# Pre-norm latent attention, then windowed attention layers with a gated MLP

A Trainium2 kernel in Tile, and a series of changes to it. Each change is traced through the code, then its result is given.

`mla` computes the latent attention and `local` the two windowed-attention and MLP layers; both record verdicts, and `general_mla` with the other general code runs only under `tc.If(taken > 0)`. `local` loops over `windows + LAG` steps. In each step it works on several windows at different distances: `qk` and `v` on the current one, `transposes` two back, `scores` three back, `values` four back, `output` six back, with MLP pieces drawn from the generator `units`. In PSUM the pools `pair0`, `psum3`, `pair1` and `pacc3` take two banks each. `tc.manual_schedule` names PE, DVE, Activation and Pool, and the scheduler derives semaphore waits and slot reuse from the recorded reads and writes of each tile.

## The inputs

The reference program's inputs, by name, type and shape:

~~~text
L0_attn_x: float32 [8, 1024, 256]
L0_attn_W_kv_down: float32 [256, 128]
L0_attn_W_k_up: float32 [128, 256]
L0_attn_W_v_up: float32 [128, 256]
L0_attn_W_q: float32 [256, 256]
L0_attn_W_q_rope: float32 [256, 32]
L0_attn_W_k_rope: float32 [128, 32]
L0_attn_W_o: float32 [256, 256]
L0_ffn_wqkv: float32 [2, 256, 1536]
L0_ffn_q_scale: float32 [2, 64]
L0_ffn_k_scale: float32 [2, 64]
L0_ffn_wo: float32 [2, 512, 256]
L0_ffn_ln_g: float32 [2, 256]
L0_ffn_ln_b: float32 [2, 256]
L0_ffn_w1: float32 [2, 256, 1364]
L0_ffn_b1: float32 [2, 1364]
L0_ffn_w2: float32 [2, 682, 256]
L0_ffn_b2: float32 [2, 256]
~~~

## The kernel

This version passes the check below. Parts that the changes do not touch are left out, as marked.

~~~python
import itertools
import math
from contextlib import ExitStack
import numpy as np
import concourse.bass as bass
import concourse.tile as tile
from concourse import mybir
from concourse._compat import with_exitstack
from concourse.masks import make_identity
F32 = mybir.dt.float32
AF = mybir.ActivationFunctionType
ALU = mybir.AluOpType
AX = mybir.AxisListType
PSUM = bass.MemoryType.PSUM
P = 128
D = 256
T = 1024
NT = T // P
EPS = 1e-5
MASKED = 1e30
TOP = 3e38
NH, HD, DR = 16, 16, 32
NPAIR = NH // 2
KD = HD + DR
VW = HD + 1
SCALE = 1.0 / math.sqrt(HD + DR)
QS = -SCALE
LOW, HIGH = 1e-30, 1e10
TURN = 1e17
DEPTH, HEADS, DH, WINDOW = 2, 8, 64, 128
INNER = HEADS * DH
HID = int(D * 4 * 2 / 3)
HCH = [(i, min(P, HID - i)) for i in range(0, HID, P)]
NHC = len(HCH)
CH = 512
NCH = T // CH
class Evacuate:
    def __init__(self, nc, pattern):
        self.nc, self.pattern, self.n = nc, pattern, 0
    def __call__(self, out, in_):
        to = self.pattern[self.n % len(self.pattern)]
        self.n += 1
        if to == "v":
            self.nc.vector.tensor_copy(out, in_)
        else:
            self.nc.scalar.copy(out, in_)
# ... lines 47 to 74 left out
):
    nc = tc.nc
    B = x.shape[0]
    const = ctx.enter_context(tc.tile_pool(name="const", bufs=1))
    dram = ctx.enter_context(tc.tile_pool(name="dram", bufs=1, space=bass.MemoryType.DRAM))
    ident = const.tile([P, P], F32, name="ident")
    make_identity(nc, ident)
    half = const.tile([P, 16], F32, name="half")
    nc.gpsimd.memset(half, -0.5)
    x2d = [dram.tile([P, NT, D], F32, tag=f"x2d{b}", name=f"x2d{b}") for b in range(B)]
    def rsqrt(out_, in_, n):
        nc.gpsimd.tensor_tensor(out_, in_, half[:, :n], ALU.pow)
    def norm_transposed(xt, dst, off, wide, tag, small, psum, evac, b):
        norm_some(xt, NT, dst, off, wide, tag, small, psum, evac, b)
    def norm_some(xt, n, dst, off, wide, tag, small, psum, evac, b):
        mv = small.tile([P, n, 2], F32, tag="mv", name=f"mv{b}")
        for t in range(n):
            st = small.tile([P, 6], F32, tag="bnst", name=f"bnst{b}_{t}")
            nc.vector.bn_stats(st, xt[:, t, :])
            nc.vector.bn_aggr(mv[:, t, :], st)
        ve = small.tile([P, n], F32, tag="ve", name=f"ve{b}")
        nc.vector.tensor_scalar(ve, mv[:, :, 1], EPS, None, ALU.add)
        rstd = small.tile([P, n], F32, tag="rstd", name=f"rstd{b}")
        rsqrt(rstd, ve, n)
        for g in range(n // 4):
            xn = wide.tile([P, 4, D], F32, tag=tag, name=f"xn{b}_{g}")
# ... lines 101 to 105 left out
            for c in range(2):
                ps = psum.tile([P, 512], F32, tag="mm", name=f"psn{b}_{g}_{c}")
# ... lines 108 to 110 left out
    def mla(ctx: ExitStack, verdict):
        wp = ctx.enter_context(tc.tile_pool(name="w_mla", bufs=1))
        p1 = ctx.enter_context(tc.tile_pool(name="p1", bufs=1))
        even = ctx.enter_context(tc.tile_pool(name="even", bufs=1))
        xp = ctx.enter_context(tc.tile_pool(name="x_mla", bufs=3))
        odd = ctx.enter_context(tc.tile_pool(name="odd", bufs=1))
        late = ctx.enter_context(tc.tile_pool(name="late", bufs=1))
        small = ctx.enter_context(tc.tile_pool(name="small1", bufs=2))
        pscore = ctx.enter_context(tc.tile_pool(name="pscore", bufs=2, space=PSUM))
        pacc = ctx.enter_context(tc.tile_pool(name="pacc", bufs=1, space=PSUM))
        psum = ctx.enter_context(tc.tile_pool(name="psum1", bufs=2, space=PSUM))
        of = (even, odd)
        on_v, on_a = Evacuate(nc, "v"), Evacuate(nc, "a")
        HALF = [slice(n * 512, (n + 1) * 512) for n in range(2)]
        def load_x(b):
            xt = xp.tile([P, NT, D], F32, tag="x", name=f"x{b}")
            for g in range(2):
                nc.sync.dma_start(
                    xt[:, 4 * g : 4 * g + 4, :],
                    x[b, g * 512 : (g + 1) * 512].rearrange("(t p) d -> p t d", p=P),
                )
            return xt
        def times(out, w, rhs, start, stop):
            nc.tensor.matmul(out, w, rhs, start=start, stop=stop)
        def flip(out, t):
            nc.tensor.transpose(out, t, ident)
        first = load_x(0)
        wkvd = wp.tile([P, 2, P], F32, name="wkvd")
        nc.scalar.dma_start(wkvd, W_kv_down.rearrange("(c p) d -> p c d", p=P))
        wqrope = wp.tile([P, 2, DR], F32, name="wqrope")
        wkrope = wp.tile([P, DR], F32, name="wkrope")
        nc.scalar.dma_start(wqrope, W_q_rope.rearrange("(c p) d -> p c d", p=P))
        nc.scalar.dma_start(wkrope, W_k_rope)
        tab = wp.tile([P, 2, T], F32, name="tab")
        nc.scalar.dma_start(tab, rope_tab)
        wqnat = wp.tile([P, 2, D], F32, name="wqnat")
        nc.sync.dma_start(wqnat, W_q.rearrange("(c p) d -> p c d", p=P))
        wknat = wp.tile([P, D], F32, name="wknat")
        nc.sync.dma_start(wknat, W_k_up)
        wv = wp.tile([P, D], F32, name="wv")
        nc.sync.dma_start(wv, W_v_up)
        wout = late.tile([P, 2, D], F32, name="wout")
        nc.sync.dma_start(wout, W_o.rearrange("(c p) d -> p c d", p=P))
        wqr = wp.tile([P, 2, P], F32, name="wqr")
        wkr = wp.tile([P, 1, P], F32, name="wkr")
        HR = DR // 2
# ... lines 157 to 161 left out
        wq = wp.tile([P, 2, 2, 4, 2, HD], F32, name="wq")
        wk = wp.tile([P, 2, 4, 2, HD], F32, name="wk")
        mask = wp.tile([P, 2], F32, name="mask")
# ... lines 165 to 178 left out
        for i in range(2):
            t = of[i].tile([P, NT, NH * VW + 32 - VW], F32, name=f"v{i}")
# ... lines 181 to 183 left out
        ers = [late.tile([P, 1280 + 2048 * c], F32, name=f"er{c}") for c in range(2)]
        most = wp.tile([P, B * 12], F32, name="most")
        least = wp.tile([P, B * 12], F32, name="least")
        class Batch:
            def __init__(self, b):
                self.b = b
                self.sums = {}
            def load(self):
                self.x = load_x(self.b) if self.b else first
            def statistics(self, n, part):
                b = self.b
                if part == 0:
                    if n == 0:
                        self.found = []
                    self.mv = small.tile([P, 4, 2], F32, tag="mv", name=f"mv{b}_{n}")
                mv = self.mv
                st = small.tile([P, 2, 6], F32, tag="bnst", name=f"bnst{b}_{n}_{part}")
# ... lines 201 to 206 left out
                ve = small.tile([P, 4], F32, tag="ve", name=f"ve{b}_{n}")
                nc.vector.tensor_scalar(ve, mv[:, :, 1], EPS, None, ALU.add)
                rstd = small.tile([P, 4], F32, tag="rstd", name=f"rstd{b}_{n}")
                rsqrt(rstd, ve, 4)
                self.found.append((mv, rstd))
            def normalise(self, n, part):
                mv, rstd = self.found[n]
                if part == 0:
                    if n == 0:
                        self.xn = []
                    self.xn.append(p1.tile([P, 4, D], F32, tag="xn", name=f"xn{self.b}_{n}", bufs=3))
# ... lines 218 to 223 left out
            def turn(self, n):
                if n == 0:
                    self.xnT = p1.tile([P, 2, T], F32, tag="xnT", name=f"xnT{self.b}")
                for c in range(2):
                    ps = psum.tile([P, 512], F32, tag="mm", name=f"psn{self.b}_{n}_{c}")
                    for i in range(4):
                        flip(ps[:, i * P : (i + 1) * P], self.xn[n][:, i, c * P : (c + 1) * P])
                    on_a(self.xnT[:, c, HALF[n]], ps)
            def dense(self, name, ws, rhs, n, c):
                if c == 0:
                    self.sums[name, n] = psum.tile([P, 512], F32, tag="mm", name=f"{name}{self.b}_{n}")
                ps = self.sums[name, n]
                times(ps, ws[c], rhs[c][:, HALF[n]], c == 0, c == len(ws) - 1)
                return self.sums.pop((name, n)) if c == len(ws) - 1 else None
            def down(self, n, c):
                if n == c == 0:
                    self.xnc = [self.xnT[:, 0, :], self.xnT[:, 1, :]]
                    self.ckvT = p1.tile([P, T], F32, tag="ckvT", name=f"ckvT{self.b}")
                ps = self.dense("psc", [wkvd[:, 0, :], wkvd[:, 1, :]], self.xnc, n, c)
                if ps is not None:
                    on_a(self.ckvT[:, HALF[n]], ps)
            def rope_q(self, n, c):
                if n == c == 0:
                    self.rq = p1.tile([P, T], F32, tag="rq", name=f"rq{self.b}")
                ps = self.dense("psrq", [wqr[:, 0, :], wqr[:, 1, :]], self.xnc, n, c)
                if ps is not None:
                    nc.vector.tensor_tensor(self.rq[:, HALF[n]], ps, tab[:, 0, HALF[n]], ALU.mult)
            def rope_k(self, n):
                if n == 0:
                    self.rk = p1.tile([P, T], F32, tag="rk", name=f"rk{self.b}")
                ps = self.dense("psrk", [wkr[:, 0, :]], [self.ckvT], n, 0)
                nc.vector.tensor_tensor(self.rk[:, HALF[n]], ps, tab[:, 1, HALF[n]], ALU.mult)
            def query(self, m, n, c):
                if m == 0 and n == 1 and c == 0:
                    self.q = of[self.b % 2].tile([P, 2, T], F32, tag="q", name=f"q{self.b}")
                ps = self.dense(f"psq{m}_", [wq[:, 0, m, :], wq[:, 1, m, :]], self.xnc, n, c)
                if ps is not None:
                    on_a(self.q[:, m, HALF[n]], ps)
            def keys(self, m, n):
                if n == 0:
                    if m == 0:
                        self.k = []
                    for e in range(2):
                        g = 2 * m + e
                        self.k.append(of[self.b % 2].tile([P, T], F32, tag=f"k{g}", name=f"k{self.b}_{g}"))
# ... lines 269 to 273 left out
            def value(self, g):
                self.v = vs[self.b % 2]
                ps = psum.tile([P, 512], F32, tag="mm", name=f"psv{self.b}_{g}")
                for i in range(2):
                    t = 2 * g + i
                    times(ps[:, i * D : (i + 1) * D], self.ckvT[:, t * P : (t + 1) * P], wv, True, True)
                on_v(
                    self.v[:, 2 * g : 2 * g + 2, : NH * VW].rearrange("p a (h d) -> p a h d", h=NH)[..., :HD],
                    ps.rearrange("p (a h d) -> p a h d", a=2, h=NH),
                )
            def block(self, c, kb):
                q0 = max(c * 512, kb * P)
                w = (c + 1) * 512 - q0
                at = 0
                for i in list(range(4 * c + 1)) + [4 * c + 1, 4 * c + 3, 4 * c + 2]:
                    if i == kb:
                        break
                    at += (c + 1) * 512 - max(c * 512, i * P)
                return q0, w, ers[c][:, at : at + w]
            def rotary(self, c, kb):
                q0, w, er = self.block(c, kb)
                ps = psum.tile([P, 512], F32, tag="mm", name=f"psR{self.b}_{c}_{kb}")
# ... lines 296 to 304 left out
            def start(self):
                b = self.b
                self.onat = late.tile([P, NT, NH, HD], F32, tag="onat", name=f"onat{b}")
                self.rs = small.tile([P, NT, NH], F32, tag="rs", name=f"rs{b}")
                self.acc = {}
            def scores(self, key, parts):
                two = [pscore.tile([P, 2, 512], F32, tag="sc", name=f"sc{self.b}_{key}_{i}") for i in range(2)]
# ... lines 312 to 322 left out
                for i, sc in enumerate(two):
                    pt = late.tile([P, 2, 512], F32, tag="pt", name=f"pt{self.b}_{key}_{i}", bufs=6)
                    nc.scalar.activation(pt, sc, AF.Exp, scale=SCALE)
                    pts.append(pt)
                return pts
            def turned(self, parts, pts):
                c, g, kb = parts[0]
                _, w, er = self.block(c, kb)
                if len(parts) == 2 and parts[1][1] == g:
                    er = ers[c][:, sum(512 for i in range(4 * c + 1)) :][:, :512]
                    w = 512
                er = er.unsqueeze(1)
                for pt in pts:
                    t = pt.rearrange("p j (s w) -> p (j s) w", w=w)
                    nc.vector.tensor_tensor(t, t, er.to_broadcast([P, 1024 // w, w]), ALU.mult)
            def values(self, parts, pts):
                lo, ended = 0, []
                for c, g, kb in parts:
                    q0, w, _ = self.block(c, kb)
                    if kb == 0:
                        self.acc[g] = pacc.tile([P, 512], F32, tag=f"acc{g % 2}", name=f"acc{self.b}_{c}_{g}")
# ... lines 344 to 351 left out
                    if kb == 4 * c + 3:
                        oT = late.tile([P, 512], F32, tag="oaT", name=f"oaT{self.b}_{c}_{g}", bufs=2)
# ... lines 354 to 356 left out
            def finished(self, c, g, oT):
                ps = psum.tile([P, 4, 4, 32], F32, tag="mm", name=f"pst{self.b}_{c}_{g}")
                for i in range(4):
                    flip(ps[:, i].rearrange("p h d -> p (h d)"), oT[:, i * P : (i + 1) * P])
                r = self.rs[:, 4 * c : 4 * c + 4, 4 * g : 4 * g + 4]
                nc.vector.reciprocal(r, ps[:, :, :, HD])
                nc.vector.tensor_tensor(
                    self.onat[:, 4 * c : 4 * c + 4, 4 * g : 4 * g + 4, :], ps[:, :, :, :HD],
                    r.unsqueeze(3).to_broadcast([P, 4, 4, HD]), ALU.mult,
                )
            def out_turn(self, t):
# ... lines 368 to 371 left out
                ps = psum.tile([P, 4, P], F32, tag="mm", name=f"pso{self.b}_{t}")
# ... lines 373 to 375 left out
                self.oTs[t] = late.tile([P, 4, P], F32, tag="oT", name=f"oT{self.b}_{t}", bufs=2)
                on_a(self.oTs[t], ps)
            def out_add(self, t, i):
                if i == 0:
                    self.adds[t] = psum.tile([P, 2, D], F32, tag="mm", name=f"psx{self.b}_{t}")
# ... lines 381 to 389 left out
        def at(step, who, name, *args):
            beside.setdefault(step, []).append((who, name, args))
# ... lines 392 to 431 left out
        def do(b, step, only=(-1, 0, 1)):
            for who, name, args in beside.get(step, []):
                if who in only and 0 <= b + who < B:
                    getattr(batches[b + who], name)(*args)
# ... lines 436 to 444 left out
        E = mybir.EngineType
# ... lines 446 to 465 left out
        ok = small.tile([P, 2, B * 12], F32, tag="okr", name="okr", bufs=1)
# ... lines 467 to 469 left out
    ST = CH // P
    NF = HID // P
    FULL = NF * P
    REST = HID - FULL
    def local(ctx: ExitStack, verdict):
        wa = ctx.enter_context(tc.tile_pool(name="w_att", bufs=1))
        small = ctx.enter_context(tc.tile_pool(name="small3", bufs=4))
        px = ctx.enter_context(tc.tile_pool(name="l_x", bufs=3))
        pxT = ctx.enter_context(tc.tile_pool(name="l_xT", bufs=2))
        p1 = ctx.enter_context(tc.tile_pool(name="l1", bufs=1))
        p2 = ctx.enter_context(tc.tile_pool(name="l2", bufs=2))
        ppair = [ctx.enter_context(tc.tile_pool(name="pair0", bufs=1, space=PSUM))]
        psum = ctx.enter_context(tc.tile_pool(name="psum3", bufs=2, space=PSUM))
        ppair.append(ctx.enter_context(tc.tile_pool(name="pair1", bufs=1, space=PSUM)))
        pacc = ctx.enter_context(tc.tile_pool(name="pacc3", bufs=1, space=PSUM))
        evac = Evacuate(nc, "a")
        ones = p1.tile([P, 32], F32, name="ones_l")
        nc.gpsimd.memset(ones, 1.0)
        rest_hid = p1.tile([P, CH], F32, name="rest_hid")
        nc.gpsimd.memset(rest_hid, 0.0)
        nc.gpsimd.memset(rest_hid[32:64], 1.0)
        stats = p1.tile([P, 2, B * DEPTH * NT], F32, name="stats")
        xs = [dram.tile([P, NT, D], F32, tag=f"xs{b}", name=f"xs{b}") for b in range(B)]
        ys = [dram.tile([T + 1, D], F32, tag=f"y{i}", name=f"y{i}") for i in range(3)]
        spot = p1.tile([1, 2], F32, name="spot")
        nc.gpsimd.memset(spot, 0.0)
        zero = p1.tile([1, P], F32, name="zero")
# ... lines 497 to 499 left out
        H = DH // 2
        def load_attention(l):
            w = {}
            w["qkv"] = wa.tile([P, 2, 3 * INNER], F32, tag="qkv", name=f"l_qkv{l}")
            nc.sync.dma_start(w["qkv"], wqkv[l].rearrange("(c p) e -> p c e", p=P))
            for name, src in (("cos", xpos_cos), ("sin", xpos_sin)):
                w[name] = wa.tile([P, NT, 2, DH], F32, tag=name, name=f"l_{name}{l}")
                nc.scalar.dma_start(w[name], src)
                f = wa.tile([P, 2, DH], F32, tag=f"f{name}", name=f"l_f{name}{l}")
# ... lines 509 to 518 left out
        def load_o(l):
            w = wa.tile([P, 4, D], F32, tag="o", name=f"l_o{l}")
            for g in range(2):
                for j in range(4):
                    h = 4 * g + j
                    nc.sync.dma_start(
                        w[32 * j : 32 * j + 32, 2 * g : 2 * g + 2],
                        wo[l, h * DH : (h + 1) * DH].rearrange("(a p) e -> p a e", a=2),
                    )
            return w
        def load_mlp(l):
            w = {}
            w["1"] = wa.tile([P, 2, 2 * NF + 1, P], F32, tag="1", name=f"l_1{l}")
            w["b1"] = wa.tile([P, 2 * NF + 1], F32, tag="b1", name=f"l_b1{l}")
            w["2"] = wa.tile([P, NF + 1, D], F32, tag="2", name=f"l_2{l}")
            w["gain"] = wa.tile([P, 2], F32, tag="gain", name=f"l_g{l}")
            w["shift"] = wa.tile([P, 2], F32, tag="shift", name=f"l_s{l}")
# ... lines 536 to 565 left out
        def load_x2(b, n):
            xt = p1.tile([P, ST, D], F32, tag="x2", name=f"x2_{b}_{n}")
            nc.sync.dma_start(xt, x2d[b][:, ST * n : ST * n + ST])
            return xt
        def statistics(t, key):
            mv = small.tile([P, ST, 2], F32, tag="mv", name=f"mv{key}")
            for i in range(ST):
                st = small.tile([P, 6], F32, tag="bnst", name=f"bnst{key}_{i}")
                nc.vector.bn_stats(st, t[:, i, :])
                nc.vector.bn_aggr(mv[:, i, :], st)
            ve = small.tile([P, ST], F32, tag="ve", name=f"ve{key}")
            nc.vector.tensor_scalar(ve, mv[:, :, 1], EPS, None, ALU.add)
            rstd = small.tile([P, ST], F32, tag="rstd", name=f"rstd{key}")
            rsqrt(rstd, ve, ST)
            return mv, rstd
        def normalise(t, found):
            mv, rstd = found
            for i in range(ST):
                nc.vector.tensor_scalar(
                    t[:, i, :], t[:, i, :], mv[:, i, 0:1], rstd[:, i : i + 1], ALU.subtract, ALU.mult
                )
        def turn(dst, off, t, key, w=None):
            for c in range(2):
                ps = psum.tile([P, CH], F32, tag="mm", name=f"pst{key}_{c}")
# ... lines 590 to 598 left out
        def stream(b, l):
            xs_ = px.tile([P, NT, D], F32, tag="xs", name=f"xs{b}_{l}")
# ... lines 601 to 611 left out
            xT = pxT.tile([P, 2, T + 1], F32, tag="xT", name=f"xT{b}_{l}")
# ... lines 613 to 616 left out
        qT = p1.tile([P, 4, T], F32, name="qT")
        pairs = [pool.tile([P, 4, 2 * P], F32, name=f"pair{i}") for i, pool in enumerate(ppair)]
# ... lines 619 to 621 left out
        class Pass:
            def __init__(self, n, l, b, w, x_, xT):
                self.n, self.l, self.b, self.w, self.x_, self.xT = n, l, b, w, x_, xT
                self.y = ys[n % 3]
                self.hs, self.rot, self.vs, self.kTs, self.pts, self.oTs = {}, {}, {}, {}, {}, {}
            def key(self, i):
                return f"{self.b}_{self.l}_{i}"
            def left(self, i):
                return (self.xT[:, 0, 1 + i * P : 1 + (i + 1) * P], self.xT[:, 1, i * P : (i + 1) * P])
            def qk(self, i):
                key, w = self.key(i), self.w
                A, S = w["cos"], w["sin"]
# ... lines 634 to 640 left out
                sq = p1.tile([P, 2, HEADS, DH], F32, tag="sq", name=f"sq{key}")
                nc.scalar.activation(sq, qk, AF.Square)
                t1 = p1.tile([P, 2, HEADS, DH], F32, tag="t1", name=f"t1{key}", bufs=3)
                nc.vector.tensor_tensor(t1, qk, A[:, i].unsqueeze(2).to_broadcast([P, 2, HEADS, DH]), ALU.mult)
                t2 = p1.tile([P, 2, HEADS, DH], F32, tag="t2", name=f"t2{key}")
                for lo, hi in ((0, H), (H, 0)):
                    nc.vector.tensor_tensor(
                        t2[:, :, :, lo : lo + H], qk[:, :, :, hi : hi + H],
                        S[:, i, :, lo : lo + H].unsqueeze(2).to_broadcast([P, 2, HEADS, H]), ALU.mult,
                    )
                ss = small.tile([P, 2, HEADS], F32, tag="ss", name=f"ss{key}")
                nc.vector.tensor_reduce(ss, sq, AX.X, ALU.add)
                nc.vector.tensor_scalar(ss, ss, 1e-24, None, ALU.max)
                rn = small.tile([P, 2, HEADS], F32, tag="rn", name=f"rn{key}")
                rsqrt(rn.rearrange("p i h -> p (i h)"), ss.rearrange("p i h -> p (i h)"), 2 * HEADS)
# ... lines 656 to 658 left out
            def v(self, i):
                key = self.key(i)
                pv = psum.tile([P, INNER], F32, tag="mm", name=f"pv{key}")
                for c in range(2):
                    nc.tensor.matmul(
                        pv, self.left(i)[c], self.w["qkv"][:, c, 2 * INNER :], start=(c == 0), stop=(c == 1)
                    )
                self.vs[i] = p1.tile([P, INNER], F32, tag="v", name=f"v{key}", bufs=6)
                evac(self.vs[i], pv)
            def transposes(self, i, n):
                key = self.key(i)
                if n == 0:
                    dst = qT[:, :, i * P : (i + 1) * P]
                else:
                    dst = self.kTs[i] = p1.tile([P, 4, P], F32, tag="kT", name=f"kT{key}", bufs=2)
                ps = psum.tile([P, 4, P], F32, tag="mm", name=f"psq{key}_{n}")
                flat = self.rot[i][:, n].rearrange("p h d -> p (h d)")
                for c in range(4):
                    nc.tensor.transpose(ps[:, c, :], flat[:, c * P : (c + 1) * P], ident)
                evac(dst, ps)
                if n == 1:
                    del self.rot[i]
            def scores(self, i, g):
# ... lines 682 to 697 left out
                pt = p1.tile([P, 4, 2 * P], F32, tag="pt", name=f"pt{key}", bufs=5)
# ... lines 699 to 709 left out
            def values(self, i, turn):
                vs, pts = self.vs, self.pts
                if turn == 0:
                    self.o = pacc.tile([P, 2, 4, P], F32, tag="acc", name=f"o{self.key(i)}")
# ... lines 714 to 735 left out
            def divide(self, i):
                key, oTs, o = self.key(i), self.oTs, self.o
                s = o[:, :, 2, :]
                rs = p2.tile([P, 2, P], F32, tag="lrs", name=f"rs{key}")
                nc.vector.reciprocal(rs, s)
                if i % 2 == 0:
                    oTs[i // 2] = p2.tile([P, 4, 2 * P], F32, tag="oT", name=f"oT{key}")
# ... lines 743 to 749 left out
            def output(self, n):
                oT = self.oTs.pop(n)
                x_, y, key = self.x_, self.y, f"{self.b}_{self.l}"
                two = slice(2 * n, 2 * n + 2)
                ps = psum.tile([P, 2, D], F32, tag="mm", name=f"psw{key}_{n}")
                for i in range(2):
                    for c in range(4):
                        nc.tensor.matmul(
                            ps[:, i, :], oT[:, c, i * P : (i + 1) * P], self.w["o"][:, c, :],
                            start=(c == 0), stop=(c == 3),
                        )
                nc.vector.tensor_tensor(x_[:, two], ps, x_[:, two], ALU.add)
                rows = slice(2 * n * P, (2 * n + 2) * P)
                nc.sync.dma_start(y[rows, :P].rearrange("(t p) d -> p t d", p=P), x_[:, two, :P])
                rows = slice(2 * n * P + 1, (2 * n + 2) * P + 1)
                nc.sync.dma_start(y[rows, P:].rearrange("(t p) d -> p t d", p=P), x_[:, two, P:])
                m, o = divmod(2 * n + 2, ST)
                if o == 0:
                    self.hs[m - 1] = p2.tile([P, ST, D], F32, tag="h", name=f"h{key}_{m - 1}")
                    rows = slice((m - 1) * CH, m * CH)
                    nc.sync.dma_start(self.hs[m - 1], y[rows].rearrange("(t p) d -> p t d", p=P))
# ... lines 771 to 774 left out
        def look_at_chunk(k):
            if k < len(chunks):
                n, m = chunks[k]
                found[k] = statistics(made[n].hs[m], f"h{made[n].key(m)}")
        def norm_chunk(k):
            if k < len(chunks):
                n, m = chunks[k]
                normalise(made[n].hs[m], found.pop(k))
        def turn_chunk(k, w):
            if k < len(chunks):
                n, m = chunks[k]
                ds[k] = p2.tile([P, 2, CH], F32, tag="d", name=f"d{made[n].key(m)}")
                turn(ds[k], 0, made[n].hs.pop(m), f"h{made[n].key(m)}", w)
        def mlp():
# ... lines 789 to 795 left out
            for k, (q, n) in enumerate(chunks):
# ... lines 797 to 799 left out
                def up(i):
                    ps = psum.tile([P, CH], F32, tag="mm", name=f"ag{key}_{i}")
                    for c in range(2):
                        nc.tensor.matmul(ps, w["1"][:, c, i, :], d[:, c, :], start=(c == 0), stop=(c == 1))
                    return ps
                hid = p1.tile([P, NF, CH], F32, tag="hid", name=f"hid{key}")
                for i in range(NF):
                    gate = up(2 * i + 1)
                    a = up(2 * i)
                    ge = p2.tile([P, CH], F32, tag="ge", name=f"ge{key}_{i}")
# ... lines 810 to 815 left out
                ge = p2.tile([P, CH], F32, tag="ge", name=f"ge{key}_{NF}")
# ... lines 817 to 827 left out
                for g in range(ST // 2):
                    two = slice(ST * n + 2 * g, ST * n + 2 * g + 2)
                    ps = psum.tile([P, 2, D], F32, tag="mm", name=f"psy{key}_{g}")
# ... lines 831 to 852 left out
        LAG = 11
        windows = len(passes) * NT
        streams = {}
        def ahead(n):
            if n < len(passes):
                l, b = passes[n]
                if n not in streams:
                    streams[n] = stream(b, l)
                return next(streams[n])
# ... lines 862 to 867 left out
        next(units)
        def each(step, name, back, *args):
            j = step - back
            if 0 <= j < windows:
                n, i = divmod(j, NT)
                getattr(made[n], name)(i, *args)
        E = mybir.EngineType
        with tc.manual_schedule(engines={E.PE, E.DVE, E.Activation, E.Pool}):
            for step in range(windows + LAG):
                n, i = divmod(step, NT)
                if step < windows and i == 0:
                    l, b = passes[n]
                    if n and b == 0:
                        o = w["o"]
                        w = load_attention(l)
                        w["o"] = o
                    made[n] = Pass(n, l, b, w, *ready.pop(n))
                late = step < windows and n and i == 0 and b == 0
                attend = step < windows and not late
                end = windows + 2 <= step < windows + 4
                each(step, "transposes", 2, 0)
                each(step, "values", 4, 0)
                each(step, "scores", 3, 0)
                each(step, "transposes", 2, 1)
                if attend:
                    each(step, "qk", 0)
                else:
                    for _ in range(1 + end):
                        next(units, None)
                each(step, "scores", 3, 1)
                nc.scalar.activation(spot[:, 1:], spot[:, :1], AF.Gelu)
                each(step, "values", 4, 1)
                if attend:
                    each(step, "v", 0)
                    if step >= LAG:
                        next(units, None)
                j = step - 6
                if 0 <= j < windows and j % 2 == 0:
                    made[j // NT].output(j % NT // 2)
                elif 0 <= j < windows - 1 and (j + 1) % (B * NT) == 0:
                    w["o"] = load_o(passes[(j + 1) // NT][0])
                if step >= LAG - 2 and not end:
                    next(units, None)
                nc.scalar.activation(spot[:, 1:], spot[:, :1], AF.Exp)
                if late:
                    each(step, "qk", 0)
                    each(step, "v", 0)
                if i >= NT - 5 and step < windows:
                    got = ahead(n + 1)
                    if got:
                        ready[n + 1] = got
            for _ in units:
                pass
        ok = p1.tile([P, 2, B * DEPTH * NT], F32, name="okl")
        for m, top in enumerate((HIGH, 1 / LOW)):
            nc.vector.tensor_scalar(ok[:, m, :], stats[:, m, :], top, None, ALU.is_le)
        verdict.add(ok.rearrange("p m n -> p (m n)"), "local")
    def general_mla(ctx: ExitStack):
        wp = ctx.enter_context(tc.tile_pool(name="w_mla", bufs=1))
        xp = ctx.enter_context(tc.tile_pool(name="x_mla", bufs=2))
        p1 = ctx.enter_context(tc.tile_pool(name="p1", bufs=1))
        p2 = ctx.enter_context(tc.tile_pool(name="p2", bufs=2))
        small = ctx.enter_context(tc.tile_pool(name="small1", bufs=4))
        psum = ctx.enter_context(tc.tile_pool(name="psum1", bufs=3, space=PSUM))
        evac = Evacuate(nc, "va")
        def load_x(b):
            xt = xp.tile([P, NT, D], F32, tag="x", name=f"x{b}")
            for g in range(2):
                nc.sync.dma_start(
                    xt[:, 4 * g : 4 * g + 4, :],
                    x[b, g * 512 : (g + 1) * 512].rearrange("(t p) d -> p t d", p=P),
                )
            return xt
        xt = load_x(0)
        wkvd = wp.tile([P, 2, P], F32, name="wkvd")
        nc.sync.dma_start(wkvd, W_kv_down.rearrange("(c p) d -> p c d", p=P))
        wqa = wp.tile([P, 2, P], F32, name="wqa")
        wqb = wp.tile([P, 2, P], F32, name="wqb")
        wka = wp.tile([P, P], F32, name="wka")
        wkb = wp.tile([P, P], F32, name="wkb")
        wq = wp.tile([P, 2, NPAIR, P], F32, name="wq")
        wk = wp.tile([P, NPAIR, P], F32, name="wk")
        for t in (wqa, wqb, wka, wkb, wq, wk):
            nc.gpsimd.memset(t, 0.0)
        HR = DR // 2
# ... lines 953 to 974 left out
        cosT = wp.tile([P, T], F32, name="cosT")
        nc.sync.dma_start(cosT, rope_cos)
        sinT = wp.tile([P, T], F32, name="sinT")
        nc.sync.dma_start(sinT, rope_sin)
        wv = wp.tile([P, D], F32, name="wv")
        nc.sync.dma_start(wv, W_v_up)
        wout = wp.tile([P, 2, D], F32, name="wout")
        nc.sync.dma_start(wout, W_o.rearrange("(c p) d -> p c d", p=P))
        mask = wp.tile([P, T], F32, name="mask")
# ... lines 984 to 988 left out
        def rope(dst, wa, wb, rhs, scale, name):
            k = len(rhs)
            for n in range(2):
                cols = slice(n * 512, (n + 1) * 512)
                parts = []
                for w, tab, s in ((wa, cosT, "a"), (wb, sinT, "b")):
                    ps = psum.tile([P, 512], F32, tag="mm", name=f"ps{name}{s}{n}")
                    for c in range(k):
                        nc.tensor.matmul(ps, w[c], rhs[c][:, cols], start=(c == 0), stop=(c == k - 1))
                    r = p2.tile([P, 512], F32, tag=f"rope{s}", name=f"r{name}{s}{n}", bufs=1)
# ... lines 999 to 1001 left out
        for b in range(B):
            xnT = p2.tile([P, 2, T], F32, tag="xnT", name=f"xnT{b}")
            norm_transposed(xt, xnT, 0, p2, "xn", small, psum, evac, f"a{b}")
            ckvT = p2.tile([P, T], F32, tag="ckvT", name=f"ckvT{b}")
            for n in range(2):
                cols = slice(n * 512, (n + 1) * 512)
                ps = psum.tile([P, 512], F32, tag="mm", name=f"psc{b}_{n}")
# ... lines 1009 to 1011 left out
            rq = p2.tile([P, T], F32, tag="rq", name=f"rq{b}")
            rope(rq, [wqa[:, 0, :], wqa[:, 1, :]], [wqb[:, 0, :], wqb[:, 1, :]],
                 [xnT[:, 0, :], xnT[:, 1, :]], QS, f"q{b}_")
            rk = p2.tile([P, T], F32, tag="rk", name=f"rk{b}")
            rope(rk, [wka], [wkb], [ckvT], 1.0, f"k{b}_")
            v = p2.tile([P, NT, D], F32, tag="v", name=f"v{b}")
            for g in range(NT // 2):
                ps = psum.tile([P, 512], F32, tag="mm", name=f"psv{b}_{g}")
# ... lines 1020 to 1026 left out
            onat = p1.tile([P, NT, D], F32, tag="onat", name=f"onat{b}")
            for pr in range(NPAIR):
                qp = p2.tile([P, T], F32, tag="qp", name=f"qp{b}_{pr}")
                kp = p2.tile([P, T], F32, tag="kp", name=f"kp{b}_{pr}")
                for n in range(2):
                    cols = slice(n * 512, (n + 1) * 512)
                    ps = psum.tile([P, 512], F32, tag="mm", name=f"psk{b}_{pr}_{n}")
                    nc.tensor.matmul(ps, wk[:, pr, :], ckvT[:, cols], start=True, stop=True)
                    nc.vector.tensor_tensor(kp[:, cols], ps, rk[:, cols], ALU.add)
                    ps = psum.tile([P, 512], F32, tag="mm", name=f"psq{b}_{pr}_{n}")
# ... lines 1037 to 1041 left out
                acc = psum.tile([P, NT, 2, HD], F32, tag="acc", name=f"acc{b}_{pr}", bufs=1)
                sums = small.tile([P, NT, 2], F32, tag="sums", name=f"sums{b}_{pr}")
                for qt in range(NT):
                    nk = (qt + 1) * P
                    scs = []
                    for j in range(2):
                        rows = slice(64 * j, 64 * j + KD)
                        sc = psum.tile([P, T], F32, tag="big", name=f"sc{b}_{pr}_{qt}_{j}", bufs=2)
# ... lines 1050 to 1055 left out
                    for j, sc in enumerate(scs):
                        h = 2 * pr + j
                        key = f"{b}_{h}_{qt}"
                        pt = p2.tile([P, T], F32, tag="p", name=f"p{key}", bufs=3)
                        low = small.tile([P, 1], F32, tag="low", name=f"low{key}")
# ... lines 1061 to 1068 left out
                        for g0 in range(0, qt + 1, 4):
                            g1 = min(qt + 1, g0 + 4)
                            ps = psum.tile([P, 512], F32, tag="mm", name=f"pst{key}_{g0}")
# ... lines 1072 to 1076 left out
                            pT = p2.tile([P, 512], F32, tag="pT", name=f"pT{key}_{g0}", bufs=4)
# ... lines 1078 to 1083 left out
                rs = small.tile([P, NT, 2], F32, tag="rs", name=f"rs{b}_{pr}")
# ... lines 1085 to 1089 left out
            for t in range(NT):
                ps = psum.tile([P, 512], F32, tag="mm", name=f"pso{b}_{t}")
                for c in range(2):
                    nc.tensor.transpose(ps[:, c * P : (c + 1) * P], onat[:, t, c * P : (c + 1) * P], ident)
                oT = p2.tile([P, 2, P], F32, tag="oT", name=f"oT{b}_{t}")
                evac(oT.rearrange("p c t -> p (c t)"), ps[:, :D])
                ps = psum.tile([P, 512], F32, tag="mm", name=f"psx{b}_{t}")
# ... lines 1097 to 1102 left out
    def load_layer(l, wf):
        w = {}
        w["qkv"] = wf.tile([P, 2, 3 * INNER], F32, name=f"wqkv{l}")
        w["o"] = wf.tile([P, INNER // P, D], F32, name=f"wo{l}")
        w["1"] = wf.tile([P, 2, 2 * HID], F32, name=f"w1_{l}")
        w["2"] = wf.tile([P, NHC, D], F32, name=f"w2_{l}")
# ... lines 1109 to 1115 left out
        w["g"] = wf.tile([P, 2], F32, name=f"lng{l}")
        w["b"] = wf.tile([P, 2], F32, name=f"lnb{l}")
        w["b2"] = wf.tile([P, 2], F32, name=f"b2_{l}")
        w["b1"] = wf.tile([P, 2, NHC], F32, name=f"b1_{l}")
# ... lines 1120 to 1132 left out
    def load_tables(wf, tmp):
        raw = {}
        for name, src in (("cos", xpos_cos), ("sin", xpos_sin)):
            raw[name] = tmp.tile([P, NT, 2, DH], F32, name=f"x{name}")
            nc.sync.dma_start(raw[name], src)
        H = DH // 2
        for l in range(DEPTH):
            s = tmp.tile([P, 2, DH], F32, name=f"sc{l}")
            r = tmp.tile([P, 2, DH], F32, name=f"scr{l}")
# ... lines 1142 to 1145 left out
            for name, f in (("cos", s), ("sin", r)):
                W[l][name] = wf.tile([P, NT, 2, DH], F32, name=f"{name}{l}")
# ... lines 1148 to 1150 left out
    def general_local(ctx: ExitStack):
        p1 = ctx.enter_context(tc.tile_pool(name="f1", bufs=1))
        p2 = ctx.enter_context(tc.tile_pool(name="f2", bufs=2))
        p3 = ctx.enter_context(tc.tile_pool(name="f3", bufs=3))
        small = ctx.enter_context(tc.tile_pool(name="small2", bufs=4))
        psum = ctx.enter_context(tc.tile_pool(name="psum2", bufs=3, space=PSUM))
        evac = Evacuate(nc, "va")
        mask = p1.tile([P, 2, WINDOW], F32, name="mask2")
# ... lines 1159 to 1167 left out
        ones = p1.tile([P, P], F32, name="ones")
        nc.gpsimd.memset(ones, 1.0)
        mean = p1.tile([P, P], F32, name="mean")
        nc.gpsimd.memset(mean, 1.0 / D)
        def load_x2(b):
            xt = p2.tile([P, NT, D], F32, tag="x2", name=f"x2_{b}")
            nc.sync.dma_start(xt, x2d[b])
            return xt
        def stream(name):
            t = p3.tile([P, 2, T + 1], F32, tag="xT", name=name)
            nc.gpsimd.memset(t[:, 1, 0:1], 0.0)
            return t
        def window(l, b, w, xT, before):
            key = f"{b}_{l}_{w}"
            A, S = W[l]["cos"], W[l]["sin"]
            lhs = (xT[:, 0, 1 + w * P : 1 + (w + 1) * P], xT[:, 1, w * P : (w + 1) * P])
            qk = psum.tile([P, 2, HEADS, DH], F32, tag="big", name=f"qk{key}", bufs=2)
# ... lines 1185 to 1190 left out
            pv = psum.tile([P, INNER], F32, tag="mm", name=f"pv{key}")
# ... lines 1192 to 1195 left out
            v = p3.tile([P, INNER], F32, tag="v", name=f"v{key}")
            evac(v, pv)
            qn = p2.tile([P, 2, HEADS, DH], F32, tag="qn", name=f"qn{key}")
            nc.scalar.activation(qn, qk, AF.Square)
            ss = small.tile([P, 2, HEADS], F32, tag="ss", name=f"ss{key}")
            nc.vector.tensor_reduce(ss, qn, AX.X, ALU.add)
            nc.vector.tensor_scalar(ss, ss, 1e-24, None, ALU.max)
            rn = small.tile([P, 2, HEADS], F32, tag="rn", name=f"rn{key}")
            rsqrt(rn.rearrange("p i h -> p (i h)"), ss.rearrange("p i h -> p (i h)"), 2 * HEADS)
            nc.vector.tensor_tensor(qn, qk, rn.unsqueeze(3).to_broadcast([P, 2, HEADS, DH]), ALU.mult)
            rot = p2.tile([P, 2, HEADS, DH], F32, tag="rot", name=f"rot{key}")
# ... lines 1207 to 1209 left out
            t2 = p1.tile([P, 2, HEADS, DH], F32, tag="t2", name=f"t2{key}")
            H = DH // 2
# ... lines 1212 to 1218 left out
            for i, pool in ((0, p2), (1, p3)):
                ps = psum.tile([P, 4, P], F32, tag="mm", name=f"psq{key}_{i}")
# ... lines 1221 to 1223 left out
                t = pool.tile([P, 4, P], F32, tag="qT" if i == 0 else "kT", name=f"qkT{key}_{i}")
# ... lines 1225 to 1230 left out
            acc = psum.tile([P, HEADS, DH], F32, tag="acc", name=f"acc{key}", bufs=1)
            sums = small.tile([P, HEADS], F32, tag="wsums", name=f"sums{key}")
            for g in range(2):
                sc = psum.tile([P, 4, 2, WINDOW], F32, tag="big", name=f"sc{key}_{g}", bufs=2)
                pt = p2.tile([P, 4, 2, WINDOW], F32, tag="p", name=f"p{key}_{g}")
                for i in range(4):
# ... lines 1237 to 1242 left out
                    low = small.tile([P, 1], F32, tag="wlow", name=f"low{key}_{h}")
# ... lines 1244 to 1252 left out
                for i0 in range(0, 4, per):
                    ps = psum.tile([P, 4, P], F32, tag="mm", name=f"pst{key}_{g}_{i0}")
# ... lines 1255 to 1257 left out
                    pT = p3.tile([P, 4, P], F32, tag="pT", name=f"pT{key}_{g}_{i0}")
# ... lines 1259 to 1265 left out
            rs = small.tile([P, HEADS], F32, tag="wrs", name=f"rs{key}")
            nc.vector.reciprocal(rs, sums)
            o = p1.tile([P, HEADS, DH], F32, tag="o", name=f"o{key}")
            nc.vector.tensor_tensor(o, acc, rs.unsqueeze(2).to_broadcast([P, HEADS, DH]), ALU.mult)
            return (kT, v), o.rearrange("p h d -> p (h d)")
        def attention(l, b, xT):
            xA = stream(f"xA{b}_{l}")
            kv = None
            for n in range(NCH):
                oT = p1.tile([P, 4, CH], F32, tag="oT", name=f"oT{b}_{l}_{n}")
                for i in range(CH // P):
                    kv, o = window(l, b, n * (CH // P) + i, xT, kv)
                    ps = psum.tile([P, 4, P], F32, tag="mm", name=f"pso{b}_{l}_{n}_{i}")
# ... lines 1279 to 1282 left out
                for m in range(2):
                    ps = psum.tile([P, CH], F32, tag="mm", name=f"psw{b}_{l}_{n}_{m}")
# ... lines 1285 to 1291 left out
        def mlp(l, b, xA):
            xM = stream(f"xM{b}_{l}")
            w = W[l]
            for n in range(NCH):
                key = f"{b}_{l}_{n}"
                h = (xA[:, 0, 1 + n * CH : 1 + (n + 1) * CH], xA[:, 1, n * CH : (n + 1) * CH])
                mu = psum.tile([P, CH], F32, tag="mm", name=f"mu{key}")
                for c in range(2):
                    nc.tensor.matmul(mu, mean, h[c], start=(c == 0), stop=(c == 1))
                d = p1.tile([P, 2, CH], F32, tag="d", name=f"d{key}")
                dd = p1.tile([P, 2, CH], F32, tag="t2", name=f"dd{key}")
# ... lines 1303 to 1305 left out
                var = psum.tile([P, 4], F32, tag="mm", name=f"var{key}")
# ... lines 1307 to 1312 left out
                ve = small.tile([P, 4], F32, tag="wve", name=f"ve{key}")
                nc.vector.tensor_scalar(ve, var, EPS, None, ALU.add)
                rstd = small.tile([P, 4], F32, tag="wrstd", name=f"rstd{key}")
                rsqrt(rstd, ve, 4)
                diag = p1.tile([P, 4, P], F32, tag="o", name=f"diag{key}")
                for t in range(4):
                    nc.vector.tensor_scalar(diag[:, t, :], ident, rstd[:, t : t + 1], None, ALU.mult)
                rb = psum.tile([P, CH], F32, tag="mm", name=f"rb{key}")
# ... lines 1321 to 1326 left out
                hid = p1.tile([P, NHC, CH], F32, tag="hid", name=f"hid{key}")
                for i, (h0, m) in enumerate(HCH):
                    ag = psum.tile([P, 2, CH], F32, tag="big", name=f"ag{key}_{i}", bufs=2)
# ... lines 1330 to 1335 left out
                    ge = p2.tile([P, CH], F32, tag="ge", name=f"ge{key}_{i}")
# ... lines 1337 to 1341 left out
                for o in range(2):
                    ps = psum.tile([P, CH], F32, tag="mm", name=f"psy{key}_{o}")
# ... lines 1344 to 1353 left out
        for b in range(B):
# ... lines 1355 to 1359 left out
            for g in range(NT // 2):
                ps = psum.tile([P, 2, D], F32, tag="mm", name=f"psf{b}_{g}")
# ... lines 1362 to 1377 left out
    good = const.tile([P, 16], F32, name="good")
    nc.gpsimd.memset(good, 1.0)
    class Verdict:
        def __init__(self):
            self.n = 0
        def add(self, ok, name):
            nc.vector.tensor_reduce(good[:, self.n : self.n + 1], ok, AX.X, ALU.min)
            self.n += 1
        def __call__(self, r, name):
            ok = const.tile([P, r.shape[1]], F32, tag="ok", name=f"ok{name}", bufs=1)
            nc.vector.tensor_scalar(ok, r, LOW, None, ALU.is_ge)
            nc.vector.scalar_tensor_tensor(ok, r, HIGH, ok, ALU.is_le, ALU.mult)
            self.add(ok, name)
# ... lines 1391 to 1395 left out
    bad = const.tile([P, 1], F32, name="bad")
    nc.vector.tensor_reduce(bad, good, AX.X, ALU.min)
    nc.vector.tensor_scalar(bad, bad, -1.0, 1.0, ALU.mult, ALU.add)
    column = const.tile([P, 1], F32, name="column")
    nc.gpsimd.memset(column, 1.0)
    count = const.tile([1, 1], mybir.dt.int32, name="count")
    with tc.tile_pool(name="psum_v", bufs=1, space=PSUM) as psum:
        ps = psum.tile([1, 1], F32, name="psbad")
# ... lines 1404 to 1406 left out
    with tc.If(taken > 0):
        with ExitStack() as one:
            general_mla(one)
        with ExitStack() as weights:
            for l in range(DEPTH):
                load_layer(l, weights.enter_context(tc.tile_pool(name=f"w_ffn{l}", bufs=1)))
            tables = weights.enter_context(tc.tile_pool(name="tables", bufs=1))
            with tc.tile_pool(name="rawtables", bufs=1) as tmp:
# ... lines 1415 to 1442 left out
_INS = [
# ... lines 1444 to 1448 left out
def _build(inputs):
# ... lines 1450 to 1452 left out
    for name, a in [(n, inputs[n]) for n in _INS] + list(_tables().items()):
        a = np.ascontiguousarray(a)
        arrays[f"in_{name}_dram"] = a
        args.append(
            nc.dram_tensor(f"in_{name}_dram", a.shape, mybir.dt.from_np(a.dtype), kind="ExternalInput").ap()
        )
    shape = arrays["in_L0_attn_x_dram"].shape
    args.append(nc.dram_tensor("out_0_dram", shape, F32, kind="ExternalOutput").ap())
# ... lines 1461 to 1463 left out
def kernel(**inputs):
    from concourse.bass_utils import run_bass_kernel_spmd as run
    nc, arrays = _build(inputs)
    r = run(nc, [arrays], core_ids=[0])
    return r.results[0]["out_0_dram"]
~~~

## The check

Each version is built for the chip and then run in the instruction-level simulator with its race detector on. The run must end, and the outputs must be finite and agree with the reference within bounds. A version can fail by a data race (a PSUM bank conflict among them), a semaphore race, a deadlock, NaN or inf, wrong values, a read of memory that it has not written, or a refusal by the build. The simulator fills memory that was never written with NaN and refuses most reads of bytes that still belong to an earlier tile. Tile gives a tile its slot at its first write; tiles of one tag take their slots in the order in which the code first writes them, while other ready work may be reordered; a deadlock over slots is found when the kernel is built.

## Change 1, to the kernel above

~~~diff
--- before.py
+++ after.py
@@ -491,8 +491,6 @@
         stats = p1.tile([P, 2, B * DEPTH * NT], F32, name="stats")
         xs = [dram.tile([P, NT, D], F32, tag=f"xs{b}", name=f"xs{b}") for b in range(B)]
         ys = [dram.tile([T + 1, D], F32, tag=f"y{i}", name=f"y{i}") for i in range(3)]
-        spot = p1.tile([1, 2], F32, name="spot")
-        nc.gpsimd.memset(spot, 0.0)
         zero = p1.tile([1, P], F32, name="zero")
         nc.gpsimd.memset(zero, 0.0)
         for y in ys:
@@ -895,7 +893,6 @@
                     for _ in range(1 + end):
                         next(units, None)
                 each(step, "scores", 3, 1)
-                nc.scalar.activation(spot[:, 1:], spot[:, :1], AF.Gelu)
                 each(step, "values", 4, 1)
                 if attend:
                     each(step, "v", 0)
@@ -908,7 +905,6 @@
                     w["o"] = load_o(passes[(j + 1) // NT][0])
                 if step >= LAG - 2 and not end:
                     next(units, None)
-                nc.scalar.activation(spot[:, 1:], spot[:, :1], AF.Exp)
                 if late:
                     each(step, "qk", 0)
                     each(step, "v", 0)
~~~

The change removes the `spot` tile, its memset, and the one-element Gelu and Exp activations issued in every step of `local`. Two things are to be checked: whether no remaining instruction reads or writes `spot`, and whether every real Gelu in `mlp` and Exp in `scores` has its activation table without the two `spot` activations.

`spot` is a local name of `local`. The diff deletes the line that binds it, its memset, and the two lines of the form `nc.scalar.activation(spot[:, 1:], spot[:, :1], ...)`. The body of `for step in range(windows + LAG):` is printed in full, and these two lines are the only ones in it that name the tile. Each read element 0 and wrote element 1, so neither consumed what the other produced. `spot` was a tile of its own in `p1`, so the dependencies through it were from the Pool memset to the two activations and between the activations' writes of element 1, and both ends of each go.

The two lines named Gelu and Exp on one element, so what they could leave behind was a loaded table set. The Trainium skill, page "ScalarE: Activation LUTs", states that a pass of the compiler back end puts a table load before every activation that needs one. The Gelu in `mlp` and the Exp in `scores` each name their own function, and each gets its set that way. A switch costs about 2.7 µs and changes no result.

Verdict: it passes the check.

Result: the version passed the check.

## Change 2, to the kernel above

~~~diff
--- before.py
+++ after.py
@@ -908,7 +908,6 @@
                     w["o"] = load_o(passes[(j + 1) // NT][0])
                 if step >= LAG - 2 and not end:
                     next(units, None)
-                nc.scalar.activation(spot[:, 1:], spot[:, :1], AF.Exp)
                 if late:
                     each(step, "qk", 0)
                     each(step, "v", 0)
~~~

The change removes the per-step Exp activation on `spot` and keeps the Gelu one and the memset. Two things are to be checked: whether the Exp in `scores` has its activation table when no `spot` Exp precedes it, and whether nothing depends on the value that the removed instruction left in `spot[:, 1:]`.

The step loop is printed in full, and `scores` is called in it twice per step, both times ahead of the place where the removed Exp stood. After the change the Gelu on `spot` lies between the second `scores` of one step and the first of the next, so the Gelu set can be active when the next Exp comes. The Trainium skill, page "ScalarE: Activation LUTs", states that a pass of the compiler back end puts a load before every activation that needs one. The Exp in `scores` names its own function, so its set is loaded whatever preceded it.

The memset writes 0.0 to both elements of `spot`. The kept line is `nc.scalar.activation(spot[:, 1:], spot[:, :1], AF.Gelu)`: it reads element 0 and overwrites element 1. The removed line had the same operands, so it too wrote only element 1, which the Gelu does not read. In all `windows + LAG` steps the Gelu therefore sees 0.0 from the memset and stores Gelu(0) = 0, a finite value that is never fed back.

Verdict: it passes the check.

Result: the version passed the check.

## Change 3, to the kernel above

~~~diff
--- before.py
+++ after.py
@@ -895,7 +895,6 @@
                     for _ in range(1 + end):
                         next(units, None)
                 each(step, "scores", 3, 1)
-                nc.scalar.activation(spot[:, 1:], spot[:, :1], AF.Gelu)
                 each(step, "values", 4, 1)
                 if attend:
                     each(step, "v", 0)
~~~

The change removes the per-step Gelu activation on `spot` and keeps the Exp one and the memset. Two things are to be checked: whether the Gelu activations in `mlp` have their table when no `spot` Gelu precedes them, and whether nothing depends on the value that the removed instruction left in `spot[:, 1:]`.

The step loop calls `next(units, None)`, and the MLP pieces with their Gelu run from there. The kept line, `nc.scalar.activation(spot[:, 1:], spot[:, :1], AF.Exp)`, and the Exp in `scores` can leave the Exp set active when such a piece starts. The Trainium skill, page "ScalarE: Activation LUTs", states that a pass of the compiler back end puts a load before every activation that needs one. The Gelu activations in `mlp` name their function themselves, so their set is loaded for them; an earlier one-element Gelu could save waiting time but supplied no operand.

The memset writes 0.0 to both elements of `spot`. The removed line read `spot[:, :1]` and wrote `spot[:, 1:]`. The kept Exp has the same operands: it reads element 0, which the removed line never wrote, and overwrites element 1 without reading it. Every step therefore computes Exp(0) = 1 from the memset's value. Nothing accumulates over the `windows + LAG` steps, and the stored value stays finite.

Verdict: it passes the check.

Result: the version passed the check.

## Change 4, on top of change 1

This one passes the check and is taken as given; later changes start from it.

~~~diff
--- before.py
+++ after.py
@@ -903,7 +903,7 @@
                     made[j // NT].output(j % NT // 2)
                 elif 0 <= j < windows - 1 and (j + 1) % (B * NT) == 0:
                     w["o"] = load_o(passes[(j + 1) // NT][0])
-                if step >= LAG - 2 and not end:
+                if step >= LAG - 2:
                     next(units, None)
                 if late:
                     each(step, "qk", 0)
~~~

## Change 5, on top of change 4

~~~diff
--- before.py
+++ after.py
@@ -881,29 +881,26 @@
                         w["o"] = o
                     made[n] = Pass(n, l, b, w, *ready.pop(n))
                 late = step < windows and n and i == 0 and b == 0
-                attend = step < windows and not late
-                end = windows + 2 <= step < windows + 4
-                each(step, "transposes", 2, 0)
+                if not late:
+                    each(step, "qk", 0)
                 each(step, "values", 4, 0)
                 each(step, "scores", 3, 0)
+                each(step, "transposes", 2, 0)
+                if not late:
+                    each(step, "v", 0)
+                if step >= LAG:
+                    next(units, None)
                 each(step, "transposes", 2, 1)
-                if attend:
-                    each(step, "qk", 0)
-                else:
-                    for _ in range(1 + end):
-                        next(units, None)
+                if windows + 2 <= step < windows + 4:
+                    next(units, None)
+                each(step, "values", 4, 1)
                 each(step, "scores", 3, 1)
-                each(step, "values", 4, 1)
-                if attend:
-                    each(step, "v", 0)
-                    if step >= LAG:
-                        next(units, None)
                 j = step - 6
                 if 0 <= j < windows and j % 2 == 0:
                     made[j // NT].output(j % NT // 2)
                 elif 0 <= j < windows - 1 and (j + 1) % (B * NT) == 0:
                     w["o"] = load_o(passes[(j + 1) // NT][0])
-                if step >= LAG - 2:
+                if LAG - 2 <= step and not windows + 2 <= step < windows + 4:
                     next(units, None)
                 if late:
                     each(step, "qk", 0)
~~~

The change reorders each step, with `qk` first, `values` and `scores` turn 0 ahead of `transposes` 0, and `v` and the units earlier, and alters the tail's unit count. Two things are to be checked: whether every `qT` column that `scores` reads has been written by `transposes` for that pass, and whether the three `t1` slots cover every window between `qk` and `transposes`.

`transposes` with n = 0 writes `qT[:, :, i * P : (i + 1) * P]`, the 128 columns of one window. The tag `kT` has `bufs=2`, and `transposes` turn 1 of window s-2 fills one slot before `scores` turn 1 of window s-3 runs, so the keys that both turns of `scores` find there are those of window s-3 alone. Its `pt` is `[P, 4, 2 * P]`: 128 keys against 256 queries. A window attends to itself and the one before (`general_local` passes `kv` on), so these queries are the window's own and the next window's.

At step 3 the first `scores` call handles window 0 and needs `qT` columns 0-255. Columns 0-127 were written at step 2. Columns 128-255 come from `transposes` of window 1, which the diff now issues on the line after that call. The read precedes the write, so no wait covers it, and those bytes still belong to earlier storage. In later passes it would read the previous pass's queries, which is wrong on a chip as well.

For `t1`, windows s, s-1 and s-2 are live after `qk`, which fills exactly three slots; window s-3 was last read in step s-1. That place holds.

Verdict: it reads memory that it has not written, or goes out of bounds.

Result: the version read memory that it had not written, or went out of bounds.

~~~text
RuntimeError: Attempt to read data for sbuf tensor qT_8361 (id: 905) accessed memory that's potentially conflicting with
  - x6_5354 (line 126, id: 593)
~~~
